# A change to a kernel

A Trainium2 kernel in Tile for eight cores. Each change is traced through the code before it is run; then its result is given, and at the end why.

## The reference

~~~python
import numpy as np
import jax
import jax.numpy as jnp
def _softmax(x, axis=-1):
    return jax.nn.softmax(x, axis=axis)
def _gelu(x):
    return jax.nn.gelu(x, approximate=True)
def _silu(x):
    return jax.nn.silu(x)
def _sigmoid(x):
    return jax.nn.sigmoid(x)
def _layernorm(x, axis=-1, eps=1e-05):
    m = jnp.mean(x, axis=axis, keepdims=True)
    v = jnp.var(x, axis=axis, keepdims=True)
    return (x - m) / jnp.sqrt(v + eps)
def _scatter_add(tgt, idx, src, axis=0):
    return tgt.at[idx].add(src)
def _segment_sum(src, seg, n):
    return jax.ops.segment_sum(src, seg, n)
kernel_name = 'mk_sandwich_d1_jaxref_r4_b61a87'
def setup_float32(seed: int=0):
    np.random.seed(seed)
    _w = jnp.asarray
    def _L0_attn_setup():
        import jax, jax.numpy as jnp
        import numpy as np
        N_IN = 256
        KSIZE = 31
        PAD_L = 30
        HEADS = 16
        key = jax.random.key(0)
        k1, k2 = jax.random.split(key)
        B, T, C = (2, 512, N_IN)
        x = jax.random.normal(k1, (B, T, C), dtype=jnp.float32)
        w_lin = jax.random.normal(k2, (HEADS * KSIZE, C), dtype=jnp.float32) * (1.0 / np.sqrt(C))
        return {'x': x, 'w_lin': w_lin}
    _L0_attn_in = _L0_attn_setup()
    def _L0_ffn_setup():
        import jax, jax.numpy as jnp
        import numpy as np
        HIDDEN = 256
        MOE_FF = 128
        SHARED_FF = 704
        NUM_EXPERTS = 16
        TOP_K = 2
        NORM_TOPK = True
        key = jax.random.key(0)
        ks = jax.random.split(key, 8)
        s = 0.02
        return {'layer_input': jax.random.normal(ks[0], (1, 512, HIDDEN), dtype=jnp.float32), 'gate_w': jax.random.normal(ks[1], (NUM_EXPERTS, HIDDEN), dtype=jnp.float32) * s, 'w_gate_up': jax.random.normal(ks[2], (NUM_EXPERTS, HIDDEN, 2 * MOE_FF), dtype=jnp.float32) * s, 'w_down': jax.random.normal(ks[3], (NUM_EXPERTS, MOE_FF, HIDDEN), dtype=jnp.float32) * s, 'shared_w_gate': jax.random.normal(ks[4], (SHARED_FF, HIDDEN), dtype=jnp.float32) * s, 'shared_w_up': jax.random.normal(ks[5], (SHARED_FF, HIDDEN), dtype=jnp.float32) * s, 'shared_w_down': jax.random.normal(ks[6], (HIDDEN, SHARED_FF), dtype=jnp.float32) * s, 'shared_gate_w': jax.random.normal(ks[7], (1, HIDDEN), dtype=jnp.float32) * s}
    _L0_ffn_in = _L0_ffn_setup()
    _d = {'L0_attn_x': _L0_attn_in['x'], 'L0_attn_w_lin': _L0_attn_in['w_lin'], 'L0_ffn_gate_w': _L0_ffn_in['gate_w'], 'L0_ffn_w_gate_up': _L0_ffn_in['w_gate_up'], 'L0_ffn_w_down': _L0_ffn_in['w_down'], 'L0_ffn_shared_w_gate': _L0_ffn_in['shared_w_gate'], 'L0_ffn_shared_w_up': _L0_ffn_in['shared_w_up'], 'L0_ffn_shared_w_down': _L0_ffn_in['shared_w_down'], 'L0_ffn_shared_gate_w': _L0_ffn_in['shared_gate_w']}
    _x0 = _d['L0_attn_x']
    _d['L0_attn_x'] = jax.random.normal(jax.random.fold_in(jax.random.key(0), 1), (4, 2048, 256), dtype=_x0.dtype)
    del _x0
    return _d
def reference_float32(L0_attn_x, L0_attn_w_lin, L0_ffn_gate_w, L0_ffn_w_gate_up, L0_ffn_w_down, L0_ffn_shared_w_gate, L0_ffn_shared_w_up, L0_ffn_shared_w_down, L0_ffn_shared_gate_w):
    def _L0_attn_ref(x, w_lin):
        import jax, jax.numpy as jnp
        import numpy as np
        N_IN = 256
        KSIZE = 31
        PAD_L = 30
        HEADS = 16
        B, T, C = x.shape
        H, K, P = (HEADS, KSIZE, PAD_L)
        R = C // H
        w = jnp.einsum('btc,fc->btf', x, w_lin).reshape(B, T, H, K)
        w = jax.nn.softmax(w.astype(jnp.float32), axis=-1).astype(x.dtype)
        w = w.transpose(0, 2, 1, 3)
        t_idx = jnp.arange(T)[:, None]
        s_idx = jnp.arange(T)[None, :]
        kidx = s_idx - t_idx + P
        mask = (kidx >= 0) & (kidx < K)
        kidx_c = jnp.clip(kidx, 0, K - 1)
        we = jnp.take_along_axis(w, jnp.broadcast_to(kidx_c, (B, H, T, T)), axis=-1)
        we = jnp.where(mask, we, jnp.zeros((), dtype=we.dtype))
        xh = x.reshape(B, T, H, R).transpose(0, 2, 1, 3)
        out = jnp.einsum('bhts,bhsr->bhtr', we, xh)
        return out.transpose(0, 2, 1, 3).reshape(B, T, C)
    def _L0_ffn_ref(layer_input, gate_w, w_gate_up, w_down, shared_w_gate, shared_w_up, shared_w_down, shared_gate_w):
        import jax, jax.numpy as jnp
        import numpy as np
        HIDDEN = 256
        MOE_FF = 128
        SHARED_FF = 704
        NUM_EXPERTS = 16
        TOP_K = 2
        NORM_TOPK = True
        B, S, D = layer_input.shape
        x = layer_input.reshape(-1, D)
        N = x.shape[0]
        shared = jax.nn.silu(x @ shared_w_gate.T) * (x @ shared_w_up.T) @ shared_w_down.T
        shared = shared * jax.nn.sigmoid(x @ shared_gate_w.T)
        logits = x @ gate_w.T
        probs = jax.nn.softmax(logits.astype(jnp.float32), axis=-1)
        rw, sel = jax.lax.top_k(probs, TOP_K)
        if NORM_TOPK:
            rw = rw / rw.sum(axis=-1, keepdims=True)
        rw = rw.astype(x.dtype)
        combine = jnp.zeros((N, NUM_EXPERTS), x.dtype).at[jnp.arange(N)[:, None], sel].set(rw)
        gu = jnp.einsum('nd,edf->nef', x, w_gate_up)
        g, h = jnp.split(gu, 2, axis=-1)
        h = jax.nn.silu(g) * h
        expert_out = jnp.einsum('nef,efd,ne->nd', h, w_down, combine)
        out = expert_out + shared
        return out.reshape(B, S, D)
    x = L0_attn_x
    x = x + _layernorm(_L0_attn_ref(_layernorm(x, axis=-1), L0_attn_w_lin), axis=-1)
    x = x + _layernorm(_L0_ffn_ref(_layernorm(x, axis=-1), L0_ffn_gate_w, L0_ffn_w_gate_up, L0_ffn_w_down, L0_ffn_shared_w_gate, L0_ffn_shared_w_up, L0_ffn_shared_w_down, L0_ffn_shared_gate_w), axis=-1)
    return x
_drawn_inputs = setup_float32
def setup_float32(seed=0):
    import zlib
    import numpy as np
    out = dict(_drawn_inputs(seed))
    spreads = {}
    factors = {}
    for name, (base, spread) in spreads.items():
        noise = np.random.default_rng([zlib.crc32(name.encode()), seed]).standard_normal(out[name].shape)
        drawn = base * np.exp(spread * noise) if base else spread * noise
        out[name] = jnp.asarray(drawn.astype(out[name].dtype))
    for name, factor in factors.items():
        out[name] = (out[name] * factor).astype(out[name].dtype)
    return out
def setup_inputs():
    return {k: jnp.asarray(v).astype(jnp.bfloat16) for k, v in setup_float32(0).items()}
def reference(**inputs):
    out = reference_float32(**{k: v.astype(jnp.float32) for k, v in inputs.items()})
    return jax.tree.map(lambda v: v.astype(jnp.bfloat16), out)
~~~

## The kernel

This version passes the check below. Parts that the changes do not touch are left out, as marked.

~~~python
import ml_dtypes
import numpy as np
import concourse.bass as bass
import concourse.tile as tile
from concourse import mybir
from concourse.libnrt import (
    PhysicalAddress,
    get_dma_mask_from_physical,
    logical_to_physical_core_id,
)
from contextlib import ExitStack
BF = mybir.dt.bfloat16
HF = mybir.dt.float16
F32 = mybir.dt.float32
AF = mybir.ActivationFunctionType
OP = mybir.AluOpType
AX = mybir.AxisListType
NT = 8
CT = 2
NCH = NT // CT
N = CT * 128
H, K, R = 16, 31, 16
ROW = 272
SKR = 1026
# ... lines 25 to 30 stand in the diff
def sub(ap, off, dims):
    return bass.AP(ap.tensor, ap.offset + off, [list(ap.ap[0])] + [list(d) for d in dims])
def kernel(tc: tile.TileContext, ins: dict, outs: list) -> None:
    nc = tc.nc
    x = ins["L0_attn_x"][:].flatten_outer_dims()
    w_lin = ins["L0_attn_w_lin"][:]
    gate_w = ins["L0_ffn_gate_w"][:]
    w_gu = ins["L0_ffn_w_gate_up"][:]
    w_dn = ins["L0_ffn_w_down"][:]
    sw_g = ins["L0_ffn_shared_w_gate"][:]
    sw_u = ins["L0_ffn_shared_w_up"][:]
    sw_d = ins["L0_ffn_shared_w_down"][:]
    sgw = ins["L0_ffn_shared_gate_w"][:]
    out = outs[0][:].flatten_outer_dims()
    flags_np = np.repeat((np.arange(8) % 2).astype(np.float32), 32).reshape(256, 1)
# ... lines 46 to 51 stand in the diff
    with ExitStack() as st:
        P = lambda name, bufs, **kw: st.enter_context(tc.tile_pool(name=name, bufs=bufs, **kw))
        const = P("const", 1)
        big = P("big", 1)
        wk = P("wk", 3)
        small = P("small", 6)
        psA = P("psA", 2, space=bass.MemoryType.PSUM)
        psG = P("psG", 4, space=bass.MemoryType.PSUM)
        psC = P("psC", 2, space=bass.MemoryType.PSUM)
        land = big.tile([128, 8, NT, 256], BF, name="land")
        cc = st.enter_context(
            tc.collective(replica_groups=[list(range(8))], shared_outs=[land[:]], sems=NCH)
# ... lines 64 to 66 left out
        idb = const.tile([128, 128], BF, name="idb")
        idh = const.tile([128, 128], HF, name="idh")
        wl = const.tile([124, 4, 256], BF, name="wl")
        xt = [big.tile([128, n, 256], BF, name=f"xt{i}") for i, n in enumerate((2, 3, 3))]
        XT = [xt[0][:, 0, :], xt[0][:, 1, :]] + [xt[1][:, i, :] for i in range(3)] + [xt[2][:, i, :] for i in range(3)]
        xh = const.tile([32, 256], BF, name="xh")
        fl = const.tile([32, 1], F32, name="fl")
        nc.scalar.dma_start(idb[:], idb_t[:])
        nc.scalar.dma_start(wl[:], w_lin.rearrange("(i f) c -> f i c", f=124))
        nc.scalar.dma_start(idh[:], idh_t[:])
        xsrc = x[bass.ds(pid * 1024, 1024), :].rearrange("(t p) c -> p t c", p=128)
# ... lines 78 to 82 left out
        mhalf = const.tile([128, CT], F32, name="mhalf")
        nc.gpsimd.memset(mhalf[:], -0.5)
        Ep = [big.tile([128, SKR], HF, name=f"Ep{i}") for i in range(NW)]
        xw = [big.tile([128, 4, 2, 136], HF, name=f"xw{i}") for i in range(NW)]
        dum = const.tile([128, 2], F32, name="dum")
        xnp = [big.tile([128, ROW], HF, name=f"xnp{g}") for g in range(NT)]
        xnh = const.tile([32, ROW], HF, name="xnh")
        def ones_view(ap):
            return sub(ap, 16, [[17, 16]])
        nc.vector.memset(ones_view(xnh[:]), 1.0)
        for g in range(NT):
            nc.vector.memset(ones_view(xnp[g][:]), 1.0)
        for i in range(NW):
            nc.gpsimd.memset(Ep[i][:], 0.0)
            nc.vector.memset(xw[i][:], 0.0)
        gw = const.tile([17, 256], BF, name="gw")
        swg = const.tile([128, 6, 256], BF, name="swg")
        swu = const.tile([128, 6, 256], BF, name="swu")
        swd = const.tile([128, 2, 704], BF, name="swd")
        wgu = [big.tile([128, 4, 2, 256], BF, name=f"wgu{q}") for q in range(4)]
        wdn = [big.tile([128, 4, 256], BF, name=f"wdn{q}") for q in range(4)]
        for tl, src in ((swg, sw_g), (swu, sw_u)):
            nc.scalar.dma_start(tl[:, 0:5, :], src[0:640, :].rearrange("(i f) c -> f i c", f=128))
        nc.scalar.activation(dum[:, 0:1], mhalf[:, 0:1], AF.Exp)
        for tl, src in ((swg, sw_g), (swu, sw_u)):
# ... lines 108 to 113 stand in the diff
            weight_loads.append(lambda q=q: nc.sync.dma_start(
                wgu[q][:], w_gu[q * 4:q * 4 + 4].rearrange("e (i d) f -> d e i f", d=128)))
            weight_loads.append(lambda q=q: nc.sync.dma_start(
                wdn[q][:], w_dn[q * 4:q * 4 + 4].rearrange("e f d -> f e d")))
        def next_load(k=1):
            for _ in range(k):
                if weight_loads:
                    weight_loads.pop(0)()
        wlT = const.tile([128, 2, 8, K, 2], BF, name="wlT")
        for c in range(2):
            ps = psA.tile([128, 4 * 124], BF, name="ps_wl", tag="a")
            for i in range(4):
                nc.tensor.transpose(ps[:, i * 124:(i + 1) * 124], wl[:, i, c * 128:(c + 1) * 128], idb[0:124, 0:124])
            nc.scalar.copy(
                sub(wlT[:], c * K * H, [[1, 2], [2 * K, 8], [2, K]]),
                ps[:].rearrange("p (a h k) -> p a h k", a=2, k=K),
            )
        def rstd_of(mv, n, parts=128):
            rs = small.tile([128, CT], F32, name="rs", tag="rs", bufs=20)
            ve = small.tile([128, CT], F32, name="ve", tag="ve")
            nc.vector.tensor_scalar(
                out=ve[:parts, 0:n], in0=mv[:parts, 0:n, 1], scalar1=EPS, scalar2=None, op0=OP.add)
            nc.gpsimd.tensor_tensor(
                out=rs[:parts, 0:n], in0=ve[:parts, 0:n], in1=mhalf[:parts, 0:n], op=OP.pow)
            return rs
        def bn(src, parts=128):
            s6 = small.tile([128, 6], F32, name="s6", tag="s6")
            nc.vector.bn_stats(out=s6[:parts], in_=src)
            return s6
        def neg_mr(mv, rs, parts=128):
            nb = small.tile([128, 1], F32, name="nb", tag="nb")
            nc.vector.scalar_tensor_tensor(
                out=nb[:parts], in0=mv, scalar=-1.0, in1=rs, op0=OP.mult, op1=OP.mult)
            return nb
# ... lines 148 to 154 stand in the diff
            s6 = bn(xh[:], 32)
            mvh = small.tile([128, 1, 2], F32, name="mvh", tag="mvh")
            nc.vector.bn_aggr(out=mvh[:32, 0, :], in_=s6[:32])
            A["h"] = (mvh, rstd_of(mvh, 1, 32))
        def window_view(ap):
            return sub(ap, 0, [[136, 2], [17, 8], [1, 16]])
        def halo_norm():
            mvh, rsh = A["h"]
            nc.vector.tensor_mul(rsh[:32, 0:1], rsh[:32, 0:1], fl[:])
            nc.vector.tensor_scalar(
                out=window_view(xnh[:]), in0=xh[:].rearrange("p (a h r) -> p a h r", a=2, h=8),
                scalar1=mvh[:32, 0, 0:1], scalar2=rsh[:32, 0:1], op0=OP.subtract, op1=OP.mult,
            )
            nc.sync.dma_start(xnd[0:32, :], xnh[:])
        def A_stats(t):
            s6 = bn(XT[t])
            yield
            mv = small.tile([128, 1, 2], F32, name="mv1", tag="mv1")
            nc.vector.bn_aggr(out=mv[:, 0, :], in_=s6[:])
            A[t] = (mv, rstd_of(mv, 1))
        def A_norm(t):
            mv, rs = A[t]
            xn = wk.tile([128, 256], HF, name="xn", tag="xn")
            nc.vector.tensor_scalar(
                out=xn[:], in0=XT[t], scalar1=mv[:, 0, 0:1], scalar2=rs[:, 0:1],
                op0=OP.subtract, op1=OP.mult,
            )
            nb = neg_mr(mv[:, 0, 0:1], rs[:, 0:1])
# ... lines 183 to 186 left out
            nc.scalar.copy(xT[:], pt[:])
            nc.scalar.activation(
                window_view(xnp[t][:]), XT[t].rearrange("p (a h r) -> p a h r", a=2, h=8),
                AF.Identity, scale=rs[:, 0:1], bias=nb[:],
            )
            lg = psG.tile([128, 8, K, 2], F32, name="lg", tag="g")
# ... lines 193 to 201 left out
        BAND = {}
        def xw_read(t):
            for a in range(2):
                nc.sync.dma_start(
                    xw[t % NW][a:128:2, :, a, :],
                    bass.AP(xnd, t * 128 * ROW + a * 136, [[ROW, 64], [32 * ROW, 4], [1, 136]]),
                )
        def A_soft(t):
            lg = A.pop(t)
            mx = small.tile([128, 8, 2], F32, name="mx", tag="mx")
            nc.vector.tensor_reduce(
# ... lines 213 to 219 stand in the diff
            yield
            E = Ep[t % NW]
            nc.scalar.activation(
# ... lines 223 to 229 stand in the diff
        def B1(t):
# ... lines 231 to 237 stand in the diff
            bT = B[t]
            cps = psA.tile([128, 8, 2, 17], F32, name="cps", tag="a")
            for q in range(4):
                for hp in range(8):
                    nc.tensor.matmul(
                        cps[32 * q:32 * q + 32, hp, :, :].rearrange("p a r -> p (a r)"),
                        bT[:, hp, 32 * q:32 * q + 32],
                        xw[t % NW][:, q, :, 17 * hp:17 * hp + 17],
                        start=True, stop=True,
                    )
            rz = small.tile([128, 8, 2], F32, name="rz", tag="rz")
            nc.vector.reciprocal(rz[:], cps[:, :, :, 16])
            at = wk.tile([128, 256], F32, name="at", tag="at")
            nc.vector.tensor_tensor(
                out=at[:].rearrange("p (a h r) -> p a h r", a=2, h=8),
                in0=cps[:].rearrange("p h a r -> p a h r")[:, :, :, 0:16],
                in1=rz[:].rearrange("p h a -> p a h").unsqueeze(3).to_broadcast([128, 2, 8, 16]),
                op=OP.mult,
            )
            B[t] = at
        def B3(t):
            at = B[t]
            s6 = bn(at[:])
            mv = small.tile([128, 1, 2], F32, name="mva", tag="mva")
            nc.vector.bn_aggr(out=mv[:, 0, :], in_=s6[:])
            rs = rstd_of(mv, 1)
            B[t] = (at, mv, rs)
        def B4(t):
            at, mv, rs = B[t]
            c, tt = t // CT, t % CT
            nc.vector.scalar_tensor_tensor(
                out=y[t][:], in0=at[:], scalar=rs[:, 0:1], in1=XT[t], op0=OP.mult, op1=OP.add,
            )
            s6 = bn(y[t][:])
            nc.vector.tensor_mul(shift[c][:, tt:tt + 1], mv[:, 0, 0:1], rs[:, 0:1])
            mv2 = small.tile([128, 1, 2], F32, name="mv2", tag="mv2")
            nc.vector.bn_aggr(out=mv2[:, 0, :], in_=s6[:])
            B[t] = (mv2, rstd_of(mv2, 1))
# ... lines 276 to 290 stand in the diff
            pr = psA.tile([128, 17], F32, name="pr", tag="a")
            for a in range(2):
                nc.tensor.matmul(
# ... lines 294 to 338 stand in the diff
        sdT = const.tile([128, 6, 256], BF, name="sdT")
        def wt_gate():
            ps = psC.tile([128, 2, 32], BF, name="ps_g", tag="acc")
            for c in range(2):
                nc.tensor.transpose(ps[:, c, 0:17], gw[:, c * 128:(c + 1) * 128], idb[0:17, 0:17])
            yield
            nc.scalar.copy(gwT[:], ps[:, :, 0:17])
        def wt_gu(src, dst, c):
            ps = psC.tile([128, 704], BF, name="ps_s", tag="acc")
            for i in range(6):
                n = 128 if i < 5 else 64
                nc.tensor.transpose(ps[:, i * 128:i * 128 + n], src[0:n, i, c * 128:(c + 1) * 128], idb[0:n, 0:n])
            yield
            nc.scalar.copy(dst[:, c, :], ps[:])
        def wt_d(c):
            ps = psC.tile([128, 6, 128], BF, name="ps_d", tag="acc")
            for i in range(6):
                n = 128 if i < 5 else 64
                nc.tensor.transpose(ps[0:n, i, :], swd[:, c, i * 128:i * 128 + n], idb[:])
            yield
            nc.scalar.copy(sdT[:, 0:5, c * 128:(c + 1) * 128], ps[:, 0:5, :])
            nc.scalar.copy(sdT[0:64, 5, c * 128:(c + 1) * 128], ps[0:64, 5, :])
        pend = []
        ACC = {}
        def gu(ps_, lhs, c, m, n):
            for a in range(2):
                nc.tensor.matmul(ps_[0:n, m, :], lhs(a), xn2T[c][:, a, :], start=(a == 0), stop=(a == 1))
        def down(key, h, m, w, n, first, last):
            acc = ACC[key]
            for t in range(CT):
                nc.tensor.matmul(
                    acc[:, t, :], h[0:n, m, t * 128:(t + 1) * 128], w,
                    start=first and t == 0, stop=last, skip_group_check=True,
                )
        def shared_step(c, i):
            pg = psG.tile([128, 2, N], F32, name="pg", tag="g")
            pu = psG.tile([128, 2, N], F32, name="pu", tag="g")
            blocks = [(2 * i + m, 128 if 2 * i + m < 5 else 64) for m in range(2)]
            for m, (b, n) in enumerate(blocks):
                gu(pg, lambda a: sgT[:, a, b * 128:b * 128 + n], c, m, n)
            for m, (b, n) in enumerate(blocks):
                gu(pu, lambda a: suT[:, a, b * 128:b * 128 + n], c, m, n)
            s = wk.tile([128, 2, N], HF, name="s", tag="s", bufs=4)
            h = wk.tile([128, 2, N], HF, name="h", tag="h", bufs=4)
            parts = [(slice(0, 2), 128)] if i < 2 else [(slice(0, 1), 128), (slice(1, 2), 64)]
            for ms, n in parts:
                nc.scalar.activation(s[0:n, ms, :], pg[0:n, ms, :], AF.Silu)
            for ms, n in parts:
                nc.vector.tensor_mul(h[0:n, ms, :], pu[0:n, ms, :], s[0:n, ms, :])
            def downs():
                if i == 0:
                    ACC["s", c] = psC.tile([128, CT, 256], F32, name="acc", tag="acc")
                for m, (b, n) in enumerate(blocks):
# ... lines 392 to 398 stand in the diff
            pend.append(downs)
        def expert_step(c, i):
            pg = psG.tile([128, 2, N], F32, name="pg", tag="g")
            pu = psG.tile([128, 2, N], F32, name="pu", tag="g")
            es = (2 * i, 2 * i + 1)
            for m, e in enumerate(es):
                gu(pg, lambda a: wgu[e // 4][:, e % 4, a, 0:128], c, m, 128)
            for m, e in enumerate(es):
                gu(pu, lambda a: wgu[e // 4][:, e % 4, a, 128:256], c, m, 128)
# ... lines 408 to 415 stand in the diff
                if i == 0:
                    ACC["e", c] = psC.tile([128, CT, 256], F32, name="acc", tag="acc")
                for m, e in enumerate(es):
                    down(("e", c), h, m, wdn[e // 4][:, e % 4, :], 128, e == 0, e == NE - 1)
# ... lines 420 to 431 stand in the diff
                FT[c] = (f, mv3, rstd_of(mv3, CT))
        def F2(c):
            f, mv3, rs3 = FT[c]
            b3 = small.tile([128, CT], F32, name="b3", tag="b3")
            nc.vector.scalar_tensor_tensor(
                out=b3[:], in0=mv3[:, :, 0], scalar=-1.0, in1=rs3[:], op0=OP.mult, op1=OP.mult)
            nc.vector.tensor_sub(b3[:], b3[:], shift[c][:])
            ot = wk.tile([128, CT, 256], BF, name="ot", tag="ot", bufs=NCH)
# ... lines 440 to 447 stand in the diff
                logical_to_physical_core_id(r), logical_to_physical_core_id(0)
            )).count("1") for r in range(1, 8)
        )
        def send(c):
            ot = FT[c]
            for arm in tc.SwitchCoreId([POOL], n=256):
                me = arm.logical % 8
                if me == 0:
                    if c == 0:
                        cc.wait_entry_barrier(synchronizes=[land[:]])
                    nc.gpsimd.dma_start(
                        out[c * N:(c + 1) * N, :].rearrange("(t p) d -> p t d", p=128), ot[:]
                    )
                else:
                    dst = logical_to_physical_core_id(arm.logical - me, arm.node_id_4)
                    pa = PhysicalAddress.from_phys(dst, node_id=arm.node_id_4)
                    cc.remote_dma(
                        land[:, me, c * CT:(c + 1) * CT, :], ot[:], remote_sem=cc.sems[c],
                        pid=pa.pnc, routing_id=pa.rid,
                        dma_engine_mask=get_dma_mask_from_physical(arm.pa.phys, dst),
                    )
        def recv(c):
            for arm in tc.SwitchCoreId([POOL], n=256):
                if arm.logical % 8 == 0:
                    cc.wait_inc(cc.sems[c], arrivals, acquire=[land[:, 1:8, c * CT:(c + 1) * CT, :]])
                    for t in range(CT):
                        tok = c * CT + t
                        nc.gpsimd.dma_start(
                            out.rearrange("(r t p) d -> p t r d", r=8, p=128)[:, tok, 1:8, :],
                            land[:, 1:8, tok, :],
                        )
# ... lines 479 to 498 left out
        for t in range(2, NT + 2):
            run(*([A_soft(t - 2)] + ([A_stats(t + 1)] if t + 1 < NT else [])))
            if t == 2:
                xw_read(0)
            if t == 3:
                xw_read(1)
            if t >= 3:
                band_read(t - 3)
            if t < NT:
                A_norm(t)
                xnd_write(t)
            if wt_open:
                run(wt_open.pop(0))
            if t >= 3 and wts:
                g = wts.pop(0)
                next(g)
                wt_open.append(g)
            if t >= 5:
                next_load(1)
            for f, tile_ in PRE.get(t, ()):
                f(tile_)
        band_read(NT - 1)
        xw_read(2)
        xw_read(3)
        next_load(99)
        for f, t in ((B5, 0), (B5, 1), (B6, 0), (B6, 1)):
# ... lines 525 to 576 stand in the diff
~~~

## The check

Each version is built for the chip and then run in the instruction-level simulator with its race detector on. The run must end, and the outputs must be finite and agree with the reference within bounds. A version can fail by a data race, a semaphore race, a deadlock, NaN or inf, wrong values, a read of memory that it has not written, or a refusal by the build. The simulator fills memory that was never written with NaN and refuses most reads of bytes that still belong to an earlier tile. Tile gives a tile its slot at its first write; tiles of one tag take their slots in the order in which the code first writes them, while other ready work may be reordered; a deadlock over slots is found when the kernel is built.

## Change 1, to the kernel above

~~~diff
--- before.py
+++ after.py
@@ -25,6 +25,12 @@
 NW = 4
 EPS = 1e-5
 NE = 16
+GT = 4
+NGR = NT // GT
+CAP = 128
+XR = 272
+I32 = mybir.dt.int32
+U32 = mybir.dt.uint32
 POOL = mybir.EngineType.Pool
 def input_shard_spec():
     return {}
@@ -46,6 +52,11 @@
     flags_t = nc.inline_tensor(flags_np)
     idh_t = nc.inline_tensor(np.eye(128, dtype=np.float16))
     idb_t = nc.inline_tensor(np.eye(128, dtype=np.float32).astype(ml_dtypes.bfloat16))
+    tri_t = nc.inline_tensor(16.0 * np.triu(np.ones((128, 128)), 1).astype(np.float16))
+    one_t = nc.inline_tensor(np.full((128, 128), 16.0, dtype=np.float16))
+    iota_t = nc.inline_tensor(np.tile(np.arange(16, dtype=np.float16), (128, 1)))
+    xd = [nc.dram_tensor(f"xd{g}", [CAP * NE, XR], HF) for g in range(NGR)]
+    od = [nc.dram_tensor(f"od{g}", [CAP * NE, 256], HF) for g in range(NGR)]
     xnd = nc.dram_tensor("xnd", [32 + NT * 128, ROW], HF)
     sk = [nc.dram_tensor(f"sk{i}", [128, SKR], HF) for i in range(NT)]
     cbd = [nc.dram_tensor(f"cbd{i}", [NE, CT, 128], HF) for i in range(NCH)]
@@ -108,6 +119,13 @@
             nc.sync.dma_start(tl[0:64, 5, :], src[640:704, :])
         nc.sync.dma_start(gw[0:16, :], gate_w)
         nc.sync.dma_start(gw[16:17, :], sgw)
+        tri = const.tile([128, 128], HF, name="tri")
+        one = const.tile([128, 128], HF, name="one")
+        iota = const.tile([128, 16], HF, name="iota")
+        for tl, src in ((tri, tri_t), (one, one_t), (iota, iota_t)):
+            nc.sync.dma_start(tl[:], src[:])
+        iota16 = const.tile([1, 16], HF, name="iota16")
+        nc.gpsimd.tensor_scalar(out=iota16[:], in0=iota[0:1, :], scalar1=1.0 / 16, scalar2=None, op0=OP.mult)
         nc.sync.dma_start(swd[:], sw_d.rearrange("(i d) f -> d i f", d=128))
         weight_loads = []
         for q in range(4):
@@ -148,7 +166,12 @@
         y = [big.tile([128, 256], F32, name=f"y{t}") for t in range(NT)]
         shift = [big.tile([128, CT], F32, name=f"shift{c}") for c in range(NCH)]
         xn2T = [big.tile([128, 2, N], HF, name=f"xn2T{i}") for i in range(NCH)]
-        comb = [big.tile([128, NE, CT], HF, name=f"comb{i}") for i in range(NCH)]
+        xnc = [big.tile([128, CT, XR], HF, name=f"xnc{i}") for i in range(NCH)]
+        oh = [big.tile([128, CT, 2, NE], HF, name=f"oh{i}") for i in range(NCH)]
+        ohs = [big.tile([128, CT, NE], HF, name=f"ohs{i}") for i in range(NCH)]
+        slot = [big.tile([128, CT * 2], U32, name=f"slot{i}") for i in range(NCH)]
+        flag = [big.tile([1, 1], I32, name=f"flag{i}") for i in range(NGR)]
+        gat = [big.tile([128, 256], HF, name=f"gat{t}") for t in range(NT)]
         sg = [big.tile([128, CT], F32, name=f"sg{c}") for c in range(NCH)]
         A = {}
         def halo_stats():
@@ -213,7 +236,7 @@
                 out=mx[:], in_=lg[:].rearrange("p h k b -> p h b k"), axis=AX.X, op=OP.max
             )
             yield
-            ls = wk.tile([128, 8, K, 2], F32, name="ls", tag="ls")
+            ls = wk.tile([128, 8, K, 2], F32, name="ls", tag="ls", bufs=2)
             nc.vector.tensor_tensor(
                 out=ls[:], in0=lg[:], in1=mx[:].unsqueeze(2).to_broadcast([128, 8, K, 2]), op=OP.subtract,
             )
@@ -223,7 +246,7 @@
                 sub(E[:], 4, [[128, 8], [1, 2 * K]]), ls[:].rearrange("p h k b -> p h (k b)"), AF.Exp)
             nc.sync.dma_start(sk[t][:], E[:])
         def band_read(t):
-            band = wk.tile([128, 1024], HF, name="band", tag="band", bufs=NT)
+            band = wk.tile([128, 1024], HF, name="band", tag="band", bufs=5)
             nc.sync.dma_start(band[:], bass.AP(sk[t], 0, [[32 * SKR, 4], [1024, 32], [1, 1024]]))
             BAND[t] = band
         B = {}
@@ -231,7 +254,7 @@
             pb = psA.tile([128, 8, 128], HF, name="pb", tag="a")
             for hp in range(8):
                 nc.tensor.transpose(pb[:, hp, :], BAND[t][:, 128 * hp:128 * hp + 128], idh[:])
-            bT = wk.tile([128, 8, 128], HF, name="bT", tag="bT")
+            bT = wk.tile([128, 8, 128], HF, name="bT", tag="bT", bufs=2)
             nc.scalar.copy(bT[:], pb[:])
             B[t] = bT
         def B2(t):
@@ -276,15 +299,14 @@
         def B5(t):
             mv2, rs2 = B[t]
             nb = neg_mr(mv2[:, 0, 0:1], rs2[:, 0:1])
-            xn2 = wk.tile([128, 256], HF, name="xn2", tag="xn2")
-            nc.scalar.activation(xn2[:], y[t][:], AF.Identity, scale=rs2[:, 0:1], bias=nb[:])
-            B[t] = xn2
+            nc.scalar.activation(
+                xnc[t // CT][:, t % CT, 0:256], y[t][:], AF.Identity, scale=rs2[:, 0:1], bias=nb[:])
+        LR = {}
         def B6(t):
-            xn2 = B[t]
             c, tt = t // CT, t % CT
             p2 = psA.tile([128, 2, 128], HF, name="p2", tag="a")
             for a in range(2):
-                nc.tensor.transpose(p2[:, a, :], xn2[:, a * 128:(a + 1) * 128], idh[:])
+                nc.tensor.transpose(p2[:, a, :], xnc[c][:, tt, a * 128:(a + 1) * 128], idh[:])
             nc.scalar.copy(xn2T[c][:, :, tt * 128:(tt + 1) * 128], p2[:])
         def B7(t):
             c, tt = t // CT, t % CT
@@ -294,45 +316,160 @@
                     pr[:], xn2T[c][:, a, tt * 128:(tt + 1) * 128], gwT[:, a, :],
                     start=(a == 0), stop=(a == 1),
                 )
-            lr = small.tile([128, 18], F32, name="lr", tag="lr")
-            nc.scalar.copy(lr[:, 0:17], pr[:])
-            B[t] = lr
-        def B8(t):
-            lr = B[t]
-            m8 = small.tile([128, 8], F32, name="m8", tag="m8")
-            nc.vector.max(out=m8[:], in_=lr[:, 0:16])
-            nc.vector.tensor_sub(lr[:, 17:18], m8[:, 0:1], m8[:, 1:2])
-            th = small.tile([128, 2], F32, name="th", tag="th")
-            nc.scalar.activation(th[:], lr[:, 16:18], AF.Tanh, scale=0.5)
-            B[t] = (lr, m8, th)
-        def B9(t):
-            lr, m8, th = B[t]
-            c, tt = t // CT, t % CT
-            w2 = small.tile([128, 1], F32, name="w2", tag="w2")
+            if tt == 0:
+                LR[c] = small.tile([128, CT, 18], F32, name="lr", tag="lr")
+            nc.scalar.copy(LR[c][:, tt, 0:17], pr[:])
+        def B8(c):
+            lr = LR[c]
+            m8 = small.tile([128, CT, 8], F32, name="m8", tag="m8")
+            i8 = small.tile([128, CT, 8], U32, name="i8", tag="i8")
+            for tt in range(CT):
+                nc.vector.max(out=m8[:, tt, :], in_=lr[:, tt, 0:16])
+            nc.vector.tensor_sub(lr[:, :, 17], m8[:, :, 0], m8[:, :, 1])
+            for tt in range(CT):
+                nc.vector.max_index(i8[:, tt, :], m8[:, tt, :], lr[:, tt, 0:16])
+            th = small.tile([128, CT, 2], F32, name="th", tag="th")
+            nc.scalar.activation(th[:], lr[:, :, 16:18], AF.Tanh, scale=0.5)
+            fi = small.tile([128, CT * 2], F32, name="fi", tag="fi")
+            nc.vector.tensor_copy(fi[:].rearrange("p (t k) -> p t k", k=2), i8[:, :, 0:2])
+            nc.vector.tensor_tensor(
+                out=oh[c][:].rearrange("p t k e -> p (t k) e"),
+                in0=sub(iota[:], 0, [[0, CT * 2], [1, NE]]),
+                in1=fi[:].unsqueeze(2).to_broadcast([128, CT * 2, NE]), op=OP.is_equal,
+            )
+            nc.vector.tensor_add(ohs[c][:], oh[c][:, :, 0, :], oh[c][:, :, 1, :])
+            LR[c] = th
+        def B9(c):
+            th = LR[c]
+            pp = psA.tile([128, CT, NE], F32, name="pp", tag="a")
+            c0 = (c * CT // GT) * GT // CT
+            for tt in range(CT):
+                ahead = [ohs[i][:, j, :] for i in range(c0, c + 1) for j in range(CT) if (i, j) < (c, tt)]
+                nc.tensor.matmul(pp[:, tt, :], one[0:1, :], iota16[0:1, :], start=True, stop=False)
+                for a in ahead:
+                    nc.tensor.matmul(pp[:, tt, :], one[:], a, start=False, stop=False)
+                nc.tensor.matmul(pp[:, tt, :], tri[:], ohs[c][:, tt, :], start=False, stop=True)
+            w = small.tile([128, CT, 2], F32, name="w", tag="w")
+            for k in range(2):
+                nc.vector.tensor_scalar(
+                    out=w[:, :, k], in0=th[:, :, 1], scalar1=0.5 - k, scalar2=0.5, op0=OP.mult, op1=OP.add)
             nc.vector.tensor_scalar(
-                out=w2[:], in0=th[:, 1:2], scalar1=-0.5, scalar2=0.5, op0=OP.mult, op1=OP.add)
-            c1 = small.tile([128, 16], F32, name="c1", tag="c1")
-            c2 = small.tile([128, 16], F32, name="c2", tag="c2")
-            nc.vector.tensor_scalar(
-                out=c1[:], in0=lr[:, 0:16], scalar1=m8[:, 0:1], scalar2=th[:, 1:2], op0=OP.is_ge, op1=OP.mult)
-            nc.vector.tensor_scalar(
-                out=c2[:], in0=lr[:, 0:16], scalar1=m8[:, 1:2], scalar2=w2[:], op0=OP.is_ge, op1=OP.mult)
-            nc.vector.tensor_scalar(
-                out=sg[c][:, tt:tt + 1], in0=th[:, 0:1], scalar1=0.5, scalar2=0.5, op0=OP.mult, op1=OP.add)
-            nc.vector.tensor_add(comb[c][:, :, tt], c1[:], c2[:])
-        CB = {}
-        def B10(c):
+                out=sg[c][:], in0=th[:, :, 0], scalar1=0.5, scalar2=0.5, op0=OP.mult, op1=OP.add)
+            cw = small.tile([128, CT, 2, NE], F32, name="cw", tag="cw", bufs=2)
+            nc.vector.tensor_tensor(
+                out=cw[:].rearrange("p t k e -> p (t k) e"), in0=oh[c][:].rearrange("p t k e -> p (t k) e"),
+                in1=w[:].rearrange("p t k -> p (t k)").unsqueeze(2).to_broadcast([128, CT * 2, NE]), op=OP.mult,
+            )
+            nc.vector.tensor_add(xnc[c][:, :, 256:XR], cw[:, :, 0, :], cw[:, :, 1, :])
+            ps = small.tile([128, CT, 2, NE], F32, name="ps", tag="ps", bufs=2)
+            nc.vector.tensor_tensor(
+                out=ps[:], in0=oh[c][:], in1=pp[:].unsqueeze(2).to_broadcast([128, CT, 2, NE]), op=OP.mult,
+            )
+            with nc.allow_low_precision(reason="whole numbers below 2**24"):
+                nc.vector.tensor_reduce(
+                    out=slot[c][:], in_=ps[:].rearrange("p t k e -> p (t k) e"), axis=AX.X, op=OP.add)
+        SC = {g: [] for g in range(NGR)}
+        def scatter(t):
+            c, tt, g = t // CT, t % CT, t // GT
+            for k in range(2):
+                d = nc.gpsimd.indirect_dma_start(
+                    out=xd[g][:],
+                    out_offset=bass.IndirectOffsetOnAxis(ap=slot[c][:, tt * 2 + k:tt * 2 + k + 1], axis=0),
+                    in_=xnc[c][:, tt, :], in_offset=None, bounds_check=CAP * NE - 1, oob_is_err=False,
+                )
+                for p in SC[g]:
+                    tc.declare_no_dep(d.ins, p.ins, reason="slots of different tokens are different rows")
+                SC[g].append(d)
+        def gather(t):
+            c, tt, g = t // CT, t % CT, t // GT
+            for k in range(2):
+                nc.gpsimd.indirect_dma_start(
+                    out=gat[t][:], out_offset=None, in_=od[g][:],
+                    in_offset=bass.IndirectOffsetOnAxis(ap=slot[c][:, tt * 2 + k:tt * 2 + k + 1], axis=0),
+                    bounds_check=CAP * NE - 1, oob_is_err=False,
+                    **({"compute_op": OP.add} if k else {}),
+                )
+        def count(g):
+            pcn = psA.tile([1, NE], F32, name="pcn", tag="a")
+            tl = list(range(g * GT, (g + 1) * GT))
+            for t in tl:
+                nc.tensor.matmul(pcn[:], one[:, 0:1], ohs[t // CT][:, t % CT, :], start=t == tl[0], stop=t == tl[-1])
+            nc.vector.tensor_reduce(out=flag[g][:], in_=pcn[:], axis=AX.X, op=OP.max)
+        XS = {}
+        def xs_read(g, q):
+            xs = wk.tile([128, 4, XR], HF, name="xs", tag="xs", bufs=4)
+            r = nc.sync.dma_start(
+                xs[:].rearrange("p e f -> p (e f)"),
+                bass.AP(xd[g], q * 4 * XR, [[NE * XR, 128], [1, 4 * XR]]),
+            )
+            for p in SC[g]:
+                tc.add_manual_dep(
+                    r.ins, p.ins.name,
+                    mybir.DependencyInfo(mybir.DependencyClass.Sync, mybir.DependencyReason.DATA), reason="scattered rows")
+            XS[g, q] = xs
+        def X1(g, q):
+            xs = XS[g, q]
+            px = psA.tile([128, 4, 2, 128], HF, name="px", tag="a")
+            for e in range(4):
+                for a in range(2):
+                    nc.tensor.transpose(px[:, e, a, :], xs[:, e, a * 128:(a + 1) * 128], idh[:])
+            xsT = wk.tile([128, 4, 2, 128], HF, name="xsT", tag="xsT", bufs=2)
+            nc.scalar.copy(xsT[:], px[:])
+            wc = small.tile([128, 4], F32, name="wc", tag="wc")
+            nc.vector.tensor_copy(wc[:], sub(xs[:], 256 + 4 * q, [[XR + 1, 4]]))
+            XS[g, q] = (xsT, wc)
+        def X2(g, q):
+            xsT, wc = XS[g, q]
+            pg = psG.tile([128, 4, 128], F32, name="pg", tag="g")
+            pu = psG.tile([128, 4, 128], F32, name="pu", tag="g")
+            for ps_, o in ((pg, 0), (pu, 128)):
+                for e in range(4):
+                    for a in range(2):
+                        nc.tensor.matmul(ps_[:, e, :], wgu[q][:, e, a, o:o + 128], xsT[:, e, a, :],
+                                         start=(a == 0), stop=(a == 1))
+            s = wk.tile([128, 4, 128], HF, name="s", tag="s", bufs=4)
+            nc.scalar.activation(s[:], pg[:], AF.Silu)
+            h = wk.tile([128, 4, 128], HF, name="h", tag="h", bufs=4)
+            nc.vector.tensor_mul(h[:], pu[:], s[:])
+            XS[g, q] = (h, wc)
+        def X3(g, q):
+            h, wc = XS[g, q]
+            osb = wk.tile([128, 4, 256], HF, name="osb", tag="osb", bufs=2)
+            for i in range(2):
+                po = psG.tile([128, 2, 256], F32, name="po", tag="g")
+                for j in range(2):
+                    nc.tensor.matmul(po[:, j, :], h[:, 2 * i + j, :], wdn[q][:, 2 * i + j, :], start=True, stop=True)
+                for j in range(2):
+                    e = 2 * i + j
+                    if i == 0:
+                        nc.scalar.activation(osb[:, e, :], po[:, j, :], AF.Copy, scale=wc[:, e:e + 1])
+                    else:
+                        nc.vector.tensor_scalar(
+                            out=osb[:, e, :], in0=po[:, j, :], scalar1=wc[:, e:e + 1], scalar2=None, op0=OP.mult)
+            nc.sync.dma_start(
+                bass.AP(od[g], q * 4 * 256, [[NE * 256, 128], [1, 4 * 256]]),
+                osb[:].rearrange("p e f -> p (e f)"),
+            )
+        def combine_weights(c):
             pc = psA.tile([CT * NE, 128], HF, name="pc", tag="a")
-            nc.tensor.transpose(pc[:], comb[c][:].rearrange("p e t -> p (e t)"), idh[:])
-            cT = wk.tile([CT * NE, 128], HF, name="cT", tag="cT")
+            cm = wk.tile([128, NE, CT], HF, name="cm", tag="cm", bufs=1)
+            nc.vector.tensor_copy(cm[:], xnc[c][:, :, 256:XR].rearrange("p t e -> p e t"))
+            nc.tensor.transpose(pc[:], cm[:].rearrange("p e t -> p (e t)"), idh[:])
+            cT = wk.tile([CT * NE, 128], HF, name="cT", tag="cT", bufs=1)
             nc.scalar.copy(cT[:], pc[:])
             nc.sync.dma_start(cbd[c][:].rearrange("e t n -> (e t) n"), cT[:])
-            CB[c] = []
-            for k, (e0, n) in enumerate(((0, 4), (4, 12))):
-                cb = wk.tile([128, n, N], HF, name=f"cb{k}", tag=f"cb{k}", bufs=2)
-                nc.sync.dma_start(
-                    cb[:].rearrange("p e n -> p (e n)"), bass.AP(cbd[c], e0 * N, [[0, 128], [1, n * N]]))
-                CB[c] += [(cb, e) for e in range(n)]
+        def dense(g):
+            for c in range(g * GT // CT, (g + 1) * GT // CT):
+                combine_weights(c)
+                for i in range(NE // 2):
+                    expert_step(c, i)
+                    pend.pop(0)()
+                for tt in range(CT):
+                    nc.scalar.copy(gat[c * CT + tt][:], ACC["e", c][:, tt, :])
+        def guard(g):
+            v = nc.values_load(flag[g][0:1, 0:1], min_val=0, max_val=16 * GT * 128)
+            with tc.If(v > 16 * CAP):
+                dense(g)
         gwT = const.tile([128, 2, 17], BF, name="gwT")
         sgT = const.tile([128, 2, 704], BF, name="sgT")
         suT = const.tile([128, 2, 704], BF, name="suT")
@@ -392,7 +529,7 @@
                     down(("s", c), h, m, sdT[0:n, b, :], n, b == 0, b == 5)
                 if i == 2:
                     acc = ACC["s", c]
-                    shs = wk.tile([128, CT, 256], F32, name="shs", tag="shs", bufs=2)
+                    shs = wk.tile([128, CT, 256], F32, name="shs", tag="shs", bufs=NCH)
                     for t in range(CT):
                         nc.scalar.activation(shs[:, t, :], acc[:, t, :], AF.Copy, scale=sg[c][:, t:t + 1])
                     ACC["h", c] = shs
@@ -408,8 +545,10 @@
             s = wk.tile([128, 2, N], HF, name="s", tag="s", bufs=4)
             nc.scalar.activation(s[:], pg[:], AF.Silu)
             pc2 = wk.tile([128, 2, N], HF, name="pc2", tag="pc2", bufs=3)
-            cb, ce = CB[c][2 * i]
-            nc.vector.tensor_mul(pc2[:], pu[:], cb[:, ce:ce + 2, :])
+            cb = wk.tile([128, 2, N], HF, name="cb", tag="cb", bufs=2)
+            nc.sync.dma_start(
+                cb[:].rearrange("p e n -> p (e n)"), bass.AP(cbd[c], 2 * i * N, [[0, 128], [1, 2 * N]]))
+            nc.vector.tensor_mul(pc2[:], pu[:], cb[:])
             h = wk.tile([128, 2, N], HF, name="h", tag="h", bufs=4)
             nc.gpsimd.tensor_mul(h[:], pc2[:], s[:])
             def downs():
@@ -420,12 +559,11 @@
             pend.append(downs)
         FT = {}
         def F1(c, t):
-            acc, shs = ACC["e", c], ACC["h", c]
             if t == 0:
                 FT[c] = (wk.tile([128, CT, 256], F32, name="f", tag="f", bufs=2),
                          small.tile([128, CT, 2], F32, name="mv3", tag="mv3"))
             f, mv3 = FT[c]
-            nc.vector.tensor_add(f[:, t, :], acc[:, t, :], shs[:, t, :])
+            nc.vector.tensor_add(f[:, t, :], gat[c * CT + t][:], ACC["h", c][:, t, :])
             s6 = bn(f[:, t, :])
             nc.vector.bn_aggr(out=mv3[:, t, :], in_=s6[:])
             if t == CT - 1:
@@ -440,8 +578,7 @@
             for t in range(CT):
                 z = wk.tile([128, 256], F32, name="z", tag="z")
                 nc.scalar.activation(z[:], f[:, t, :], AF.Identity, scale=rs3[:, t:t + 1], bias=b3[:, t:t + 1])
-                eng = nc.gpsimd if c < NCH - 1 else nc.vector
-                eng.tensor_add(ot[:, t, :], z[:], y[c * CT + t][:])
+                nc.vector.tensor_add(ot[:, t, :], z[:], y[c * CT + t][:])
             FT[c] = ot
         arrivals = sum(
             bin(get_dma_mask_from_physical(
@@ -525,52 +662,52 @@
             f(t)
         for g in wt_open + wts:
             run(g)
-        ATT = {
-            0: ((B1, 0),), 1: ((B1, 1), (B2, 0)), 2: ((B2, 1), (B3, 0)), 3: ((B3, 1), (B4, 0)),
-            4: ((B4, 1),), 5: ((B5, 0),), 6: ((B5, 1), (B6, 0)), 7: ((B6, 1), (B7, 0)),
-            8: ((B7, 1), (B8, 0)), 9: ((B8, 1), (B9, 0)), 10: ((B9, 1),),
-        }
-        for c in range(NCH):
-            t0 = c * CT
-            for k in range(11):
-                if k < 3:
-                    shared_step(c, k)
-                else:
-                    expert_step(c, k - 3)
-                if c == 0 and k == 0:
-                    B7(0)
-                    B7(1)
-                    B8(0)
-                    B8(1)
-                if c == 0 and k == 1:
-                    B9(0)
-                    B9(1)
-                    B10(0)
-                if c > 0 and k == 0:
-                    B10(c)
-                if len(pend) > 2:
-                    pend.pop(0)()
-                if c > 0:
-                    if k == 2:
-                        F1(c - 1, 0)
-                    if k == 3:
-                        F1(c - 1, 1)
-                    if k == 5:
-                        F2(c - 1)
-                    if k == 6:
-                        send(c - 1)
-                    if k == 10:
-                        recv(c - 1)
-                if c + 1 < NCH:
-                    if k == 0 and (c + 1) * CT >= NW:
-                        xw_read(t0 + 2)
-                        xw_read(t0 + 3)
-                    for f, tt in ATT[k]:
-                        f(t0 + 2 + tt)
-        while pend:
-            pend.pop(0)()
-        for t in range(CT):
-            F1(NCH - 1, t)
-        F2(NCH - 1)
-        send(NCH - 1)
-        recv(NCH - 1)
+        def emit(*ops):
+            for o in ops:
+                o[0](*o[1:])
+        def shared(c, k):
+            shared_step(c, k)
+            if len(pend) > 1:
+                pend.pop(0)()
+        def flush():
+            while pend:
+                pend.pop(0)()
+        def pair(c):
+            a, b = c * CT, c * CT + 1
+            return [
+                [(B1, a)], [(B1, b), (B2, a)], [(B2, b), (B3, a)], [(B3, b), (B4, a)], [(B4, b)], [(B5, a)],
+                [(B5, b), (B6, a)], [(B6, b), (B7, a)], [(B7, b)], [(B8, c)], [(B9, c)], [(scatter, a), (scatter, b)],
+            ]
+        def lanes(*seqs):
+            n = max(len(q) for q in seqs)
+            for i in range(n):
+                for q in seqs:
+                    for j in range(i * len(q) // n, (i + 1) * len(q) // n):
+                        emit(*q[j])
+        def shared_lane(c):
+            return [[(shared, c, k)] for k in range(3)]
+        def xs_lane(g):
+            return [[(xs_read, g, q)] for q in range(4)]
+        def expert_lane(g):
+            return [
+                [(X1, g, 0)], [(X2, g, 0), (X1, g, 1)], [(X3, g, 0), (X2, g, 1)], [(X1, g, 2)],
+                [(X3, g, 1), (X2, g, 2)], [(X1, g, 3)], [(X3, g, 2), (X2, g, 3)], [(X3, g, 3)],
+            ]
+        emit((xw_read, 4), (xw_read, 5))
+        tail0 = pair(0)[8:]
+        lanes([[(B7, 0)], [(B7, 1)]] + tail0[1:], pair(1)[0:6], shared_lane(0))
+        lanes(pair(1)[6:] + [[(count, 0)]], pair(2)[0:6])
+        emit((xw_read, 6), (xw_read, 7))
+        lanes(pair(2)[6:], shared_lane(1), xs_lane(0))
+        flush()
+        lanes(pair(3), expert_lane(0))
+        emit((count, 1))
+        lanes([[(gather, t)] for t in range(4)], shared_lane(2), xs_lane(1))
+        lanes(shared_lane(3))
+        flush()
+        guard(0)
+        lanes(expert_lane(1), [[(F1, 0, 0)], [(F1, 0, 1)], [(F2, 0)], [(send, 0)], [(F1, 1, 0)], [(F1, 1, 1)], [(F2, 1)], [(send, 1)]])
+        lanes([[(gather, t)] for t in range(4, 8)])
+        guard(1)
+        emit((F1, 2, 0), (F1, 2, 1), (F2, 2), (send, 2), (recv, 0), (recv, 1),
+             (F1, 3, 0), (F1, 3, 1), (F2, 3), (send, 3), (recv, 2), (recv, 3))
~~~

### Trace

**Step 1. The hunks, in order.**
- Constants: `GT = 4`, `NGR = 2`, `CAP = 128`, `XR = 272`, integer dtypes.
- DRAM: inline `tri_t`, `one_t`, `iota_t`; scratch `xd[g]` [2048, 272] and `od[g]` [2048, 256], two of each.
- SBUF constants `tri`, `one`, `iota`, `iota16`.
- `comb` becomes `xnc`, `oh`, `ohs`, `slot`, `flag`, `gat`.
- Pool depths: `ls` 2, `band` 5, `bT` 2, `shs` 4.
- `B5` to `B9` are rewritten; `B10` is replaced by `scatter`, `gather`, `count`, `xs_read`, `X1` to `X3`, `combine_weights`, `dense`, `guard`.
- `expert_step` reads a small `cb`; `F1` reads `gat`; `F2` adds on VectorE.
- The main loop becomes `lanes(...)`.

**Step 2. Slot numbers.** `B9` runs `one[0:1, :]` against `iota16[0:1, :]`. 16 times e/16 gives e. Each `ahead` matmul adds 16 × the count of an earlier token tile, and `tri`, strictly upper, adds 16 × the earlier tokens of this tile. So `pp` = 16·position + e.

For c = 0, `c0` = 0, and tile 0 has no `ahead`. For c = 1, tt = 1, `ahead` holds three tiles. For c = 2, `c0` = (4//4)·4//2 = 2, so the count restarts for group 1. The two groups in the bank of `pp` run one after the other, each opened by `start=True`; the second only clears bits after the first is complete. All operands are fp16 in SBUF. The numbers are right.

**Step 3. Operands of the router.** Does any new instruction put PSUM on GpSimd or two PSUM inputs on VectorE? `ps` takes `oh[c]` and `pp`: one from PSUM. `flag` reduces `pcn`, again one. `iota16` on `nc.gpsimd` is SBUF to SBUF. `slot` accumulates to U32 under `allow_low_precision`; `flag` uses max, which adds nothing. `oh` comes from two distinct `max_index` results, so its `is_equal` is one-hot. No illegal operand is seen.

**Step 4. Can the shorter `band` ring lock?** Reads 0 to 4 take free slots. Read 5 needs `B1(0)`, read 6 `B1(1)`, read 7 `B1(2)`. The first two belong to `PRE` or other lines left out, but `B5` and `B6` of tiles 0 and 1 follow on the printed page. `B1(2)` is emitted after `band_read(7)`. It needs `BAND[2]`, `idh` and a `psA` slot, none of which comes from a DMA queued behind read 7. `B2(2)` needs `xw_read(2)`, behind read 7, but `B1(2)` precedes it. No cycle.

For `bT` with two slots, `B1(2)` waits for `B2(0)`, `B1(3)` for `B2(1)`, `B1(4)` for `B2(2)`; each is earlier in the code.

**Step 5. Emission order in `lanes`.** The first call has lengths 5, 6 and 3, n = 6. At i = 0 only `B1(2)` runs; i = 1 adds `B7(0)` and `shared(0,0)`; i = 4 has `B9(0)`; i = 5 the scatters of tiles 0 and 1 and `shared(0,2)`. The reader of `sg[0]` is the third `downs`, popped only at `shared(1,0)`, after `B9(0)`. Scatters of 2 and 3 are in `pair(1)[6:]`, before `xs_lane(0)`; those of 4 to 7 are before `xs_lane(1)`. So `SC[g]` holds eight entries at each `xs_read`.

**Step 6. Scatters and ordering.** `declare_no_dep` drops the order between scatters of one group. Their rows are distinct by step 2: each (position, expert) pair is used once. `xs_read` then takes a Sync dependency on every entry of `SC[g]`, so completion of all eight is waited for. `gather` with `compute_op` add reads `gat[t]` written by the first gather; nothing drops that edge. The Trainium skill's DMA page warns that an accumulating DMA must wait for the earlier write; here the edge is left in place.

**Step 7. Which bytes of `xd` are written?** The read is `bass.AP(xd[g], q * 4 * XR, [[NE * XR, 128], [1, 4 * XR]])`. For q = 0, partition p takes rows 16p to 16p+3; for q = 3, rows 16p+12 to 16p+15. The four reads cover all 2048 rows of `xd[g]`.

Writers of `xd`: the name is new in this diff, and the only store is `out=xd[g][:]` in `scatter`. Each of 4 tiles × 128 tokens × 2 choices writes at most one row: 1024 rows at most. At least 1024 of 2048 rows are never written, whatever the routing. `nc.dram_tensor(f"xd{g}", ...)` gives no contents, and nothing zeroes it, whereas `Ep` and `xw` get a memset. The lines left out predate the name and cannot fill it.

For an expert with about 64 tokens, partitions from about 64 up of that expert's column in `xs` come from unwritten DRAM.

**Step 8. Do those bytes stay harmless?** `X1` transposes all 128 rows of `xs`; `wc` copies the weight of every row; `X2` and `X3` use all 128 slots. By columns a bad slot affects only its own row of `od`, and `gather` reads only used slots. If the transpose moves data exactly, the final output could be finite. But the unwritten words still go through `tensor_copy`, matmul, Silu and the multiply. The transpose is written as a matmul against identity; whether a NaN could also spread through it to the good slots is not settled here. The masking is therefore only at the end, while the read is unconditional.

**Step 9. Remaining places.** `wc` steps `XR + 1` from 256 + 4q: element 273e + 256 + 4q, the weight of expert 4q + e. `px` is 2 KiB, one bank; `po` likewise. The `xs` ring of four is freed by `X1(0,3)` before group 1. `guard` compares 16·count with 2048; about 64 tokens per expert leave the dense path untaken, though it must build. `ot` has four slots and each send precedes its `recv`. Space: `cb0`, `cb1`, `band` and others shrink by about 26 KB while about 30 KB is added; the full total cannot be formed.

**Step 10. Weighing.** The one certain fault is step 7: `xs_read(0, 0)` reads rows of `xd[0]` that no instruction writes, on every schedule. It is a read of never-written memory, and if the simulator notices it only through its NaN fill, the same fault would show as NaN on the way. Build risks (space, the If block) are only possible. The forecast is a failure through the uninitialised read.

Verdict before the run: it reads memory that it has not written, or goes out of bounds (chance of passing: 17 in 100).

### Result

The version produced NaN or inf.

~~~text
concourse.bass_interp.WorkerFailure: Worker process crashed during simulation: 1 (exit code 1), 2 (exit code 1), 3 (exit code 1), 4 (exit code 1), 5 (exit code 1), 6 (exit code 1), 7 (exit code 1), 8 (exit code 1)
Worker 1 raised bass_rust.NonfiniteError: xd0 has 75888 nan elements, 54.4921875%
(The other workers' errors are in this exception's `raised`, and on stderr.)
~~~

## Trying a fix

Step 7 found this fault. One `xs_read` covers 128 × 4 × 272 = 139264 elements of `xd0`; the 75888 nan elements, 54.4921875% of them, are exactly 279 unscattered rows out of 512. Both `xd` tensors need zeros before any scatter; the zeroed `xw` tiles have the size.

~~~diff
--- before.py
+++ after.py
@@ -107,4 +107,11 @@
             nc.gpsimd.memset(Ep[i][:], 0.0)
             nc.vector.memset(xw[i][:], 0.0)
+        ZF = {g: [] for g in range(NGR)}
+        for g in range(NGR):
+            for q in range(4):
+                ZF[g].append(nc.sync.dma_start(
+                    bass.AP(xd[g], q * 4 * XR, [[NE * XR, 128], [1, 4 * XR]]),
+                    xw[q][:].rearrange("p q a f -> p (q a f)"),
+                ))
         gw = const.tile([17, 256], BF, name="gw")
         swg = const.tile([128, 6, 256], BF, name="swg")
@@ -380,4 +387,8 @@
                 for p in SC[g]:
                     tc.declare_no_dep(d.ins, p.ins, reason="slots of different tokens are different rows")
+                for p in ZF[g]:
+                    tc.add_manual_dep(
+                        d.ins, p.ins.name,
+                        mybir.DependencyInfo(mybir.DependencyClass.Sync, mybir.DependencyReason.DATA), reason="zeroed rows")
                 SC[g].append(d)
         def gather(t):
~~~

Four stores per group write all 2048 rows, each 4 × 272 elements per partition, the same as 4 × 2 × 136 in `xw`. Every scatter waits for them, even where its order after another scatter is dropped. Empty rows give zero weights and outputs. No SBUF is added; `xw_read` gains a wait on two stores. The remaining risk is a fault in the later expert, gather or guard code that the early crash hid. Chance of passing: 77 in 100.

The patched version passed the check.

The run confirms that zero-filling both `xd` tensors cures the fault, since unused slots now hold defined zeros; it was not made on a chip. The scatter change is kept whole. The stores also add this order: `xw_read` waits for the stores out of the `xw` tile that it rewrites. The need of the manual edges is not proven.

## Why change 1 failed

The deciding rule is the check's: memory never written holds NaN, and a plain DMA whose float source holds NaN stops the run, as the message for `xd0` shows. Before the change these lines did not exist: `comb` carried the routing in SBUF and no partly filled DRAM buffer was read.

Gathers use only filled slots, and the expert matmuls keep each slot apart. Neither the code nor the message shows whether the unwritten rows would change a final output on a chip.

The trace in hindsight. The forecast named the right fault, though the run recorded it under NaN or inf. Step 7 decided it, and step 10 allowed for NaN through the "NaN fill".

Step 9 is false in its sum, "shrink by about 26 KB while about 30 KB is added": recounted per partition before padding, about 30 thousand bytes go and about 35 thousand come. Space did not stop the build.

Step 4 rests partly on `PRE`, whose lines are left out. The first result settles that the version builds, so slots and the `guard` block are no build fault. The patched version passes, so no second fault was hidden behind the first in this check. Whether NaN spreads through the transpose in step 8 stays open, as neither run tested it.

To carry over. When a dense computation is replaced by scattering rows into a fixed-capacity DRAM buffer that is then read whole, count the rows the scatter can fill against the rows read. If some are left, look for a fill of them ordered before the read; where the fill covers scattered rows too, it must also come before the scatter.
